# Transformer layer with routed experts, banded mixing, masked attention and gated feed-forward

A Trainium2 kernel in raw Bass, and a series of changes to it. Each change is traced through the code, then its result is given.

The kernel processes 32 sequences as `NG` = 8 groups of 4 and overlaps three stages A, B and C, which at iteration `it` work on groups `it` + 1, `it` and `it` - 1. Each engine walks the same list `ORDER`: iterations -1 and 0 are straight code, `Fori(1, NG - 1)` runs 1 to 6, and 7 and 8 are straight code again. In the iterations, the matmul outputs that `USES` lists rotate over PSUM banks in three rings (M with 3 banks, S with 2, T with 2), and `bank_plan` computes on the host which bank each use takes and which use held it before. On the tensor engine, `free` waits for the signal that the previous holder was drained, and `Signal.at` turns a group and a count into a semaphore value. Every other order between engines comes from explicit `then_inc` and `wait_ge` pairs, with `const`, `pd`, `pa` and `pp` used in the setup.

## The inputs

The reference program's inputs, by name, type and shape:

~~~text
x: float32 [32, 128, 128]
cond_64: float32 [32, 64]
mask_BxS_bf1: bool [32, 128]
L0_cond_wt: float32 [8, 128]
L0_cond_wg: float32 [8, 64]
L0_cond_w_gate: float32 [8, 128, 64]
L0_cond_w_up: float32 [8, 128, 64]
L0_cond_w_down: float32 [8, 64, 128]
L0_cond_sw_gate: float32 [128, 128]
L0_cond_sw_up: float32 [128, 128]
L0_cond_sw_down: float32 [128, 128]
L0_attn_W_qkv: float32 [128, 384]
L0_attn_b_qkv: float32 [384]
L0_attn_ln_w: float32 [128]
L0_attn_ln_b: float32 [128]
L0_cond2_g_norm: float32 [128]
L0_cond2_Wq: float32 [128, 1024]
L0_cond2_Wkv: float32 [128, 128]
L0_cond2_q_scale: float32 [64]
L0_cond2_k_scale: float32 [64]
L0_cond2_null_attn_bias: float32 [16]
L0_cond2_w0: float32 [1, 128]
L0_cond2_b0: float32 [128]
L0_cond2_g0: float32 [128]
L0_cond2_w1: float32 [128, 128]
L0_cond2_b1: float32 [128]
L0_cond2_g1: float32 [128]
L0_cond2_w2: float32 [128, 16]
L0_cond2_b2: float32 [16]
L0_cond2_Wout: float32 [1024, 128]
L0_cond2_g_out: float32 [128]
L0_ffn_w1_w: float32 [512, 128]
L0_ffn_w1_s: float32 [512]
L0_ffn_w2_w: float32 [512, 128]
L0_ffn_w2_s: float32 [512]
L0_ffn_h1_w: float32 [512, 512]
L0_ffn_h1_s: float32 [512]
L0_ffn_h2_w: float32 [512, 512]
L0_ffn_h2_s: float32 [512]
L0_ffn_w3_w: float32 [128, 512]
L0_ffn_w3_s: float32 [128]
~~~

## The kernel

This version passes the check below. Parts that the changes do not touch are left out, as marked.

~~~python
import concourse.bass as bass
from concourse import mybir
from contextlib import ExitStack
B, S, D = 32, 128, 128
GB = 4
NG = B // GB
GT = GB * S
E, EM = 8, 64
NC_ = E * EM // 128
NX = NC_ + 1
HEADS, DH = 16, 64
NP = HEADS // 2
NK = S + 1
HID = 512
NO = HID // 128
SPAN = 32
LN_EPS = 1e-5
BIG = 1e30
SCALE = 8.0
ORDER = (
    [("l1", o) for o in range(NO)]
    + [("kv", 0)] + [("q", c) for c in range(NP)] + [("ssq", 0), ("bias", 0), ("kT", 0), ("bias", 1), ("sim", 0)]
    + [("l2", 0), ("l2", 1), ("sim", 1), ("l2", 2), ("l2", 3)]
    + [("PT", 0), ("PV", 0), ("rw", 0), ("exp", 0), ("exp", 1), ("OT", 0), ("z", 0)]
    + [("bias", 2), ("sim", 2), ("exp", 2), ("exp", 3), ("exp", 4), ("PT", 1), ("PV", 1), ("l3", 0), ("l3", 1),
       ("OT", 1), ("z", 1)]
    + [("bias", 3), ("sim", 3), ("down", 0), ("l3", 2), ("qkv", 0), ("l3", 3), ("PT", 2), ("PV", 2), ("scores", 0),
       ("OT", 2), ("z", 2)]
    + [("l4", 0), ("move", 0), ("mix", 0), ("PT", 3), ("PV", 3), ("OT", 3), ("z", 3), ("xnT", 0), ("zT", 0)]
)
STAGE = {s: "A" for s in ("rw", "exp", "down", "qkv", "scores", "mix", "xnT")}
STAGE |= {s: "B" for s in ("kv", "q", "ssq", "bias", "kT", "sim", "PT", "PV", "OT", "z", "zT", "move")}
STAGE |= {s: "C" for s in ("l1", "l2", "l3", "l4")}
SHIFT = {"A": 1, "B": 0, "C": -1}
USES = {"rw": "M", "exp": "MMM", "down": "M", "qkv": "MMM", "scores": "M", "mix": "M", "xnT": "M",
        "kv": "M", "q": "M", "ssq": "T", "kT": "M", "sim": "S" * NP, "PT": "TTTT", "PV": "TT", "OT": "TT", "zT": "M",
        "l1": "MM", "l2": "M", "l3": "M", "l4": "M"}
BANKS = {"M": 3, "S": 2, "T": 2}
def uses(step, k):
    return "MM" if (step, k) == ("exp", NX - 1) else USES.get(step, "")
def stages_of(it):
    return [s for s in "ABC" if 0 <= it + SHIFT[s] < NG]
def bank_plan():
    last, plan = {}, {}
    for it in range(-1, NG + 1):
        active, turn, here = stages_of(it), {r: 0 for r in BANKS}, {}
        for step, k in ORDER:
            for n, ring in enumerate(uses(step, k)):
                bank = (ring, turn[ring] % BANKS[ring])
                turn[ring] += 1
                if STAGE[step] not in active:
                    continue
                here[step, k, n] = (bank, last.get(bank), it)
                last[bank] = (step, k, n, it)
        plan[it] = {u: (bank, before and (*before[:3], it - before[3])) for u, (bank, before, _) in here.items()}
    for it in range(2, NG - 1):
        assert plan[it] == plan[1], "the loop's iterations differ"
    return plan
PLAN = bank_plan()
def layer_kernel(nc, a, out):
    fp32, u8 = mybir.dt.float32, mybir.dt.uint8
    ALU, ACT, AX = mybir.AluOpType, mybir.ActivationFunctionType, mybir.AxisListType.X
    ctx = ExitStack()
    with ctx:
        def sb(name, shape, dt=fp32):
            return ctx.enter_context(nc.sbuf_tensor("sb_" + name, shape, dt))
        def sem(name):
            return ctx.enter_context(nc.semaphore("s_" + name))
        class Signal:
            def __init__(self, name, per_group):
                self.sem, self.per = sem(name), per_group
            def at(self, g, n):
                v = g * self.per + n
                return max(v, 0) if isinstance(v, int) else v
        xg = sb("xg", [128, GT])
        xs = sb("xs", [128, GB, D])
        x1 = sb("x1", [128, 2, GB, D])
# ... lines 78 to 85 left out
        NCOL = 4 * NO + 8
# ... lines 87 to 89 left out
        NROW = 9 * 128 + 2 * DH + HEADS
# ... lines 91 to 93 left out
        nbias = rows[:, 1152 + 2 * DH:NROW]
        mask = sb("mask", [128, GB, S], u8)
        ident = sb("ident", [128, 128])
        band = sb("band", [128, 128])
# ... lines 98 to 145 left out
        banks = {(r, i): ctx.enter_context(nc.psum_tensor(f"ps_{r}{i}", [128, 512], fp32))
                 for r, n in BANKS.items() for i in range(n)}
        zbank = ctx.enter_context(nc.psum_tensor("ps_z", [128, 512], fp32))
        toeplitz = nc.dram_tensor("toeplitz", (HEADS, 2 * S), fp32, kind="Internal").ap()
# ... lines 150 to 180 left out
        pt_psum = Signal("pt_psum", GB * 4)
        pt_act, pt_dve = Signal("pt_act", GB * 2), Signal("pt_dve", GB * 2)
        rden_ready = Signal("rden_ready", GB)
        pv_psum, normed = Signal("pv_psum", GB * 2), Signal("normed", GB * 2)
# ... lines 185 to 192 left out
        DRAINED = {}
        for c in range(NX):
            DRAINED |= {("exp", c, 0): (gate_copied, c + 1), ("exp", c, 2): (hidden, c + 1),
                        ("exp", c, 1): (upped, c + 1) if c < NC_ else (hidden, c + 1)}
        DRAINED |= {("rw", 0, 0): (rw_turned, 1), ("down", 0, 0): (y_copied, 1), ("qkv", 0, 0): (qk_copied, 1), ("qkv", 0, 1): (qk_copied, 2),
                    ("qkv", 0, 2): (v_ready, 1), ("scores", 0, 0): (banded, 1), ("mix", 0, 0): (mixed, 1),
                    ("xnT", 0, 0): (xn_copied, 1), ("kv", 0, 0): (kv_copied, 1), ("ssq", 0, 0): (ssq_copied, 1),
                    ("kT", 0, 0): (kT_copied, 1), ("zT", 0, 0): (zT_copied, 1), ("l4", 0, 0): (scaled, 1)}
        DRAINED |= {("q", c, 0): (q_copied, c + 1) for c in range(NP)}
        for k in range(GB):
            DRAINED |= {("sim", k, p): (biased, k * NP + p + 1) for p in range(NP)}
            DRAINED |= {("PT", k, n): ((pt_act, pt_dve)[n % 2], 2 * k + n // 2 + 1) for n in range(4)}
            DRAINED |= {("PV", k, n): (normed, 2 * k + n + 1) for n in range(2)}
            DRAINED |= {("OT", k, n): (ot_copied, 2 * k + n + 1) for n in range(2)}
        for o in range(NO):
            DRAINED |= {("l1", o, 0): (silued, o + 1), ("l1", o, 1): (l1_ready, o + 1),
                        ("l2", o, 0): (l2_ready, o + 1), ("l3", o, 0): (l3_ready, o + 1)}
        def kind(it):
            return it if isinstance(it, int) else 1
        def bank(it, step, k, n=0):
            return banks[PLAN[kind(it)][step, k, n][0]]
        def drained_before(it, step, k, n=0):
            before = PLAN[kind(it)][step, k, n][1]
            if before is None:
                return const, 0
            signal, count = DRAINED[before[:3]]
            g = it - before[3] + SHIFT[STAGE[before[0]]]
            return signal.sem, signal.at(g, count)
        def iterations(eng, steps):
            def body(it):
                for step, k in ORDER:
                    if STAGE[step] in stages_of(kind(it)) and step in steps:
                        steps[step](it, it + SHIFT[STAGE[step]], k)
            body(-1)
            body(0)
            with eng.Fori(1, NG - 1) as it:
                body(it)
            body(NG - 1)
            body(NG)
        block = ctx.enter_context(nc.Block())
        @block.sync
        def _(sp):
            def fetch(name, dst, src=None):
                sp.dma_start(dst, a[name] if src is None else src).then_inc(load[name], 16)
            fetch("cols", cols[:])
            fetch("rows", rows[:], bass.AP(tensor=a["rows"].tensor, offset=0, ap=[[0, 128], [1, NROW]]))
            fetch("wt", wt[:])
            fetch("wgT", wgT[:])
            fetch("condT", condT[:])
            fetch("pw1", pw1[:])
            fetch("pw2", pw2[:])
            fetch("pb2", pb2[:])
            fetch("xT", xT)
            fetch("wg", wg[:])
            fetch("wu", wu[:])
            fetch("wd", wd[:])
            fetch("wqkv", wqkv[:])
            sp.wait_ge(pa, 5)
            sp.dma_start(toeplitz, prev).then_inc(s_toep, 16)
            sp.wait_ge(s_toep, 16)
            sp.dma_start(pT[:], bass.AP(tensor=toeplitz.tensor, offset=0,
                                        ap=[[1, 128], [2 * S, HEADS], [1, S]])).then_inc(s_toepl, 16)
            fetch("wq2", wq2[:])
            fetch("wkv2", wkv2[:])
            fetch("wout", wout[:])
            fetch("w1", w1[:])
            fetch("w2", w2[:])
            fetch("h1", h1[:])
            fetch("h2", h2[:])
            fetch("w3", w3[:])
            def load_x(it, g, k):
                sp.wait_ge(expert_psum.sem, expert_psum.at(g, 0))
                sp.dma_start(xg[:], a["xT"][:, bass.ds(g * GT, GT)]).then_inc(x_loaded.sem, 16)
                sp.wait_ge(own_x.sem, own_x.at(g, 0))
                sp.dma_start(xs[:], a["x"][bass.ds(g * GB, GB), :, :].rearrange("b p f -> p b f"))\
                    .then_inc(xs_loaded.sem, 16)
            def load_mask(it, g, k):
                first = g * GT if isinstance(g, int) else sp.snap(g * GT)
                sp.wait_ge(mask_row.sem, mask_row.at(g, 0))
                sp.dma_start(mask[:].rearrange("p b s -> p (b s)"), a["mask"][bass.ds(first, GT)].unsqueeze(0).broadcast_to([128, GT]))\
                    .then_inc(mask_loaded.sem, 16)
            def store(it, g, k):
                sp.wait_ge(out_ready.sem, out_ready.at(g, 1))
                sp.dma_start(out[bass.ds(g * GB, GB), :, :].rearrange("b p f -> p b f"), res[:]).then_inc(stored, 16)
            iterations(sp, {"rw": load_x, "mix": load_mask, "l4": store})
            sp.wait_ge(stored, 16 * NG)
        @block.gpsimd
        def _(pool):
            pool.memset(ident[:], 0.0)
            pool.memset(band[:], 1.0 / 64.0)
            pool.memset(sel[:], 0.0)
            pool.memset(ones[:], 1.0)
            pool.memset(eps[:], LN_EPS)
            pool.memset(mhalf[:], -0.5)
            pool.memset(kbd[:], 0.0)
            pool.memset(prev, -BIG)
            pool.memset(flip, 0.0)
            pool.iota(pi[:], [[0, 1]], base=S - 1, channel_multiplier=-1).then_inc(const, 1)
            pool.wait_ge(const, 1)
            pool.affine_select(ident[:], ident[:], [[-1, 128]], ALU.not_equal, 1.0, base=0, channel_multiplier=1)
            pool.affine_select(flip, flip, [[1, 128]], ALU.not_equal, 1.0, base=1 - S, channel_multiplier=1)
            pool.affine_select(band[:], band[:], [[1, 128]], ALU.is_ge, 0.0, base=0, channel_multiplier=-1)
            pool.affine_select(sel[:].rearrange("e c (a m) -> e c a m", a=2), sel[:].rearrange("e c (a m) -> e c a m", a=2),
                               [[-2, NC_], [-1, 2], [0, EM]], ALU.not_equal, 1.0, base=0, channel_multiplier=1)
            for e in range(E):
                pool.memset(prank[:, e:e + 1], float(E - e))
            pool.tensor_copy(pos[:], pi[:]).then_inc(const, 1)
            pool.wait_ge(const, 2)
            pool.affine_select(band[:], band[:], [[-1, 128]], ALU.is_ge, 0.0, base=SPAN - 1, channel_multiplier=1)\
                .then_inc(const, 1)
            def power(out_, var, base, add, gate):
                pool.wait_ge(pd, gate)
                pool.tensor_scalar(prs[:, 0:1], var, add, 1.0, ALU.add, ALU.mult).then_inc(pg, 1)
                pool.wait_ge(pg, base)
                pool.tensor_tensor(out_, prs[:, 0:1], mhalf[:, 0:1], ALU.pow).then_inc(pg, 1)
            power(prs[:, 1:2], pmv[:, 1:2], 1, LN_EPS, 4)
            power(prs[:, 1:2], pmv[:, 1:2], 3, LN_EPS, 9)
# ... lines 310 to 316 left out
            def rsqrt(src, dst, eps_buf, which, ln, n):
                def part(it, g, k):
# ... lines 319 to 322 left out
                    pool.tensor_tensor(rstd[:, which], ve[:, which], mhalf[:, 0:GB], ALU.pow)\
                        .then_inc(ln_rstd[ln].sem, 1)
                return part
            ln1, ln2, ln3 = (rsqrt(None, None, None, w, s, n) for w, s, n in ((0, "x", 1), (1, "x", 2), (2, "z", 1)))
            def norms(it, g, k):
                pool.wait_ge(xs_loaded.sem, xs_loaded.at(g, 16))
                pool.tensor_tensor(xs[:], xs[:], lnb.unsqueeze(1).broadcast_to([128, GB, D]), ALU.add)\
                    .then_inc(xb_ready.sem, 1)
                ln1(it, g, k)
                ln2(it, g, k)
            def k_norm(it, g, k):
                pool.wait_ge(k_squares.sem, k_squares.at(g, 1))
                pool.tensor_tensor(rk[:], ss[:], mhalf[:, 0:GB], ALU.pow).then_inc(k_rnorm.sem, 1)
            def q_norm(it, g, k):
                pool.wait_ge(ssq_copied.sem, ssq_copied.at(g, 1))
                for b in range(GB):
                    cut = slice(b * HEADS, (b + 1) * HEADS)
                    pool.tensor_tensor(rq[:, cut], qss[:, cut], mhalf[:], ALU.pow).then_inc(q_rnorm.sem, 1)
            def bias(it, g, k):
                pool.wait_ge(mask_row.sem, mask_row.at(g, 1))
                pool.wait_ge(biased.sem, biased.at(g, (k - 1) * NP) if k >= 1 else biased.at(g - 1, (GB - 1) * NP))
                pool.tensor_tensor(biasm[:, k % 2, :, 1:NK], bias0[:],
                                   maskn[:, k].unsqueeze(1).broadcast_to([128, HEADS, S]), ALU.add)\
                    .then_inc(bias_ready.sem, 1)
            iterations(pool, {"mix": norms, "kv": k_norm, "ssq": q_norm, "bias": bias, "zT": ln3})
        @block.scalar
        def _(act):
            for n in range(2):
                act.wait_ge(pd, (6, 11)[n])
                act.activation(ph[1], ph[0], ACT.Silu).then_inc(pa, 1)
                act.wait_ge(pp, 1 + 2 * n)
                act.activation(ph[2], banks["S", 0][:, 0:128], ACT.Copy).then_inc(pa, 1)
            act.wait_ge(pp, 4)
            act.wait_ge(load["pb2"], 16)
            act.activation(prev[:, 0:S], banks["S", 1][0:HEADS, 0:S], ACT.Identity, bias=pb2[:]).then_inc(pa, 1)
            act.wait_ge(pd, 19)
            act.activation(rt[1], rt[0], ACT.Exp).then_inc(pa, 1)
            for n in range(4):
                act.wait_ge(pp, 6 + n)
                act.activation(bias0[:, 4 * n:4 * n + 4].rearrange("p h s -> p (h s)"),
                               banks["ST"[n // 2], n % 2][:], ACT.Copy).then_inc(pa, 1)
            def expert(it, g, c):
                act.wait_ge(expert_psum.sem, expert_psum.at(g, 3 * c + 1))
                act.wait_ge(hidden.sem, hidden.at(g, max(c - 1, 0)))
                act.activation(gs[:, c % 2], bank(it, "exp", c, 0)[:], ACT.Copy).then_inc(gate_copied.sem, 1)
            def rw_copy(it, g, k):
                act.wait_ge(rw_psum.sem, rw_psum.at(g, 1))
                act.wait_ge(expert_psum.sem, expert_psum.at(g, 0))
                act.activation(wT[:], bank(it, "rw", 0)[0:E], ACT.Copy).then_inc(rw_turned.sem, 1)
            def y_copy(it, g, k):
                act.wait_ge(y_psum.sem, y_psum.at(g, 1))
                act.wait_ge(qkv_psum.sem, qkv_psum.at(g, 0))
                act.activation(yT[:], bank(it, "down", 0)[:], ACT.Copy).then_inc(y_copied.sem, 1)
            def qk(it, g, k):
                for n, (dst, b) in enumerate(((qT, bq), (kT, bk))):
                    act.wait_ge(qkv_psum.sem, qkv_psum.at(g, n + 1))
                    act.wait_ge(scores_psum.sem, scores_psum.at(g, 0))
                    act.activation(dst[:], bank(it, "qkv", 0, n)[:], ACT.Identity, bias=b).then_inc(qk_copied.sem, 1)
            def xn(it, g, k):
                act.wait_ge(xn_psum.sem, xn_psum.at(g, 1))
                act.wait_ge(kv_psum.sem, kv_psum.at(g, 0))
                act.wait_ge(q_psum.sem, q_psum.at(g, 0))
                act.activation(xnT[:], bank(it, "xnT", 0)[:], ACT.Copy, scale=gnorm).then_inc(xn_copied.sem, 1)
            def q_tile(it, g, c):
                act.wait_ge(q_psum.sem, q_psum.at(g, c + 1))
                act.wait_ge(ssq_psum.sem, ssq_psum.at(g, max(c - 1, 0)))
                act.activation(sq[:, c % 2], bank(it, "q", c)[:], ACT.Square).then_inc(q_squared.sem, 1)
                act.wait_ge(sim_psum.sem, sim_psum.at(g, 0))
                act.activation(qs[:, c], bank(it, "q", c)[:], ACT.Copy, scale=qsc).then_inc(q_copied.sem, 1)
            def kT_copy(it, g, k):
                act.wait_ge(kT_psum.sem, kT_psum.at(g, 1))
                act.wait_ge(sim_psum.sem, sim_psum.at(g, 0))
                src = bank(it, "kT", 0)[:].rearrange("p (b s) -> p b s", b=GB)
                act.activation(kbd[0:64, :, 0, 1:NK], src[0:64], ACT.Copy, scale=ksc[0:64])
                act.activation(kbd[64:128, :, 1, 1:NK], src[64:128], ACT.Copy, scale=ksc[64:128])\
                    .then_inc(kT_copied.sem, 1)
            def exp(it, g, k):
                act.wait_ge(max_ready.sem, max_ready.at(g, k + 1))
                act.wait_ge(rden_ready.sem, rden_ready.at(g, k - 1) if k >= 1 else rden_ready.at(g - 1, GB - 1))
                for h in range(HEADS):
                    ins = act.activation(sm[:, k % 2, h], sm[:, k % 2, h], ACT.Exp, bias=nmx[:, k % 2, h:h + 1],
                                         accum_out=den[:, k % 2, h:h + 1])
                    if h % 4 == 3:
                        ins.then_inc(exps.sem, 1)
            def pt_copy(it, g, k):
                for n in (0, 2):
                    act.wait_ge(pt_psum.sem, pt_psum.at(g, 4 * k + n + 1))
                    act.wait_ge(pv_psum.sem, pv_psum.at(g, 2 * k))
                    act.activation(pT[:, 4 * n:4 * n + 4].rearrange("p h s -> p (h s)"), bank(it, "PT", k, n)[:],
                                   ACT.Copy).then_inc(pt_act.sem, 1)
            def ot_copy(it, g, k):
                for n in range(2):
                    act.wait_ge(ot_psum.sem, ot_psum.at(g, 2 * k + n + 1))
                    act.wait_ge(z_psum.sem, z_psum.at(g, k))
                    act.activation(oT[:, 4 * n:4 * n + 4].rearrange("p c s -> p (c s)"), bank(it, "OT", k, n)[:],
                                   ACT.Identity, bias=nval).then_inc(ot_copied.sem, 1)
            def zT_copy(it, g, k):
                act.wait_ge(zT_psum.sem, zT_psum.at(g, 1))
                act.wait_ge(l1_psum.sem, l1_psum.at(g, 0))
                act.activation(zT[:], bank(it, "zT", 0)[:], ACT.Copy, scale=gout).then_inc(zT_copied.sem, 1)
            def silu(it, g, o):
                act.wait_ge(l1_psum.sem, l1_psum.at(g, 2 * o + 1))
                act.wait_ge(l1_ready.sem, l1_ready.at(g, max(o - 1, 0)))
                act.activation(al[:, o % 2], bank(it, "l1", o, 0)[:], ACT.Silu, scale=w1s[:, o:o + 1])\
                    .then_inc(silued.sem, 1)
            def gelu2(it, g, o):
                act.wait_ge(l2_psum.sem, l2_psum.at(g, o + 1))
                act.wait_ge(l3_psum.sem, l3_psum.at(g, 0))
                act.activation(hB[:, o], bank(it, "l2", o)[:], ACT.Gelu, scale=h1s[:, o:o + 1]).then_inc(l2_ready.sem, 1)
            def gelu3(it, g, o):
                act.wait_ge(l3_psum.sem, l3_psum.at(g, o + 1))
                act.wait_ge(l2_psum.sem, l2_psum.at(g, NO))
                act.activation(hA[:, o], bank(it, "l3", o)[:], ACT.Gelu, scale=h2s[:, o:o + 1]).then_inc(l3_ready.sem, 1)
            act.wait_ge(load["cols"], 16)
            iterations(act, {"rw": rw_copy, "exp": expert, "down": y_copy, "qkv": qk, "xnT": xn, "q": q_tile, "kT": kT_copy,
                             "sim": exp, "PT": pt_copy, "OT": ot_copy, "zT": zT_copy,
                             "l1": silu, "l2": gelu2, "l3": gelu3})
        @block.vector
        def _(dve):
            done = [0]
            def link(ins):
                done[0] += 1
                ins.then_inc(pd, 1)
                dve.wait_ge(pd, done[0])
            def te(t):
                return t.rearrange("p (b e) -> p b e", e=E)
            def over(t):
                return t.unsqueeze(2).broadcast_to([128, B, E])
            for n in range(2):
                for m in range(2):
                    dve.memset(halves[64 * m:64 * m + 64, n:n + 1], float(n == m))
            dve.wait_ge(load["rows"], 16)
            dve.wait_ge(const, 3)
            link(dve.scalar_tensor_tensor(ph[3], pw0, pos[:], pb0, ALU.mult, ALU.add))
            link(dve.bn_stats(pst[:], ph[3]))
            link(dve.bn_aggr(pmv[:], pst[:]))
            dve.wait_ge(load["condT"], 16)
            dve.wait_ge(load["wgT"], 16)
            link(dve.tensor_tensor(cg.rearrange("p (b e) -> p b e", e=E), condT[:].unsqueeze(2).broadcast_to([64, B, E]),
                                   wgT[:].unsqueeze(1).broadcast_to([64, B, E]), ALU.mult))
            dve.wait_ge(pg, 2)
            link(dve.tensor_scalar(ph[0], ph[3], pmv[:, 0:1], prs[:, 1:2], ALU.subtract, ALU.mult))
            link(dve.tensor_tensor(ph[0], ph[0], pg0, ALU.mult))
            dve.wait_ge(pp, 2)
            link(dve.tensor_tensor(ph[3], banks["S", 1][:, 0:128], pb1, ALU.add))
            link(dve.bn_stats(pst[:], ph[3]))
            link(dve.bn_aggr(pmv[:], pst[:]))
# ... lines 470 to 484 left out
            dve.wait_ge(pp, 5)
            link(dve.tensor_scalar(lgt, banks["M", 0][:, 0:B * E], 0.5, None, ALU.mult))
            link(dve.tensor_reduce(r1[0], te(lgt), AX, ALU.max))
            link(dve.tensor_tensor(te(rt[0]), te(lgt), over(r1[0]), ALU.subtract))
# ... lines 489 to 491 left out
            link(dve.tensor_tensor(te(rt[2]), te(rt[1]), over(r1[2]), ALU.mult))
            rank = prank[:].unsqueeze(1).broadcast_to([128, B, E])
            def pick(scores, top, onehot):
                link(dve.tensor_reduce(top, te(scores), AX, ALU.max))
                link(dve.tensor_tensor(te(rt[3]), te(scores), over(top), ALU.is_equal))
                link(dve.tensor_tensor(te(rt[3]), te(rt[3]), rank, ALU.mult))
                link(dve.tensor_reduce(r1[5], te(rt[3]), AX, ALU.max))
                link(dve.tensor_tensor(te(onehot), rank, over(r1[5]), ALU.is_equal))
# ... lines 500 to 510 left out
            def row4(r):
                return r.unsqueeze(1).broadcast_to([128, GB, D])
# ... lines 513 to 529 left out
            def rw_take(it, g, k):
                dve.wait_ge(rw_psum.sem, rw_psum.at(g, 0))
                dve.tensor_copy(rg[:], route[:, bass.ds(g * GB * E, GB * E)]).then_inc(rw_taken.sem, 1)
            def values(it, g, k):
                dve.wait_ge(qkv_psum.sem, qkv_psum.at(g, 3))
                dve.wait_ge(mix_psum.sem, mix_psum.at(g, 0))
                dve.tensor_tensor(v1[:], bank(it, "qkv", 0, 2)[:].rearrange("p (b d) -> p b d", b=GB), row4(bv), ALU.add)\
                    .then_inc(v_ready.sem, 1)
            def banding(it, g, k):
                dve.wait_ge(scores_psum.sem, scores_psum.at(g, 1))
                dve.wait_ge(mix_psum.sem, mix_psum.at(g, 0))
                dve.tensor_tensor(st[:], bank(it, "scores", 0)[:].rearrange("p (b s) -> p b s", b=GB),
                                  band[:].unsqueeze(1).broadcast_to([128, GB, S]), ALU.mult).then_inc(banded.sem, 1)
            def stats(src, which, chn, g, n, var, vn):
                for b in range(GB):
# ... lines 545 to 551 left out
            def norm(dst, src, which, signal):
                for b in range(GB):
                    ins = dve.tensor_scalar(dst[:, b], src[:, b], mv[:, which, b, 0:1], rstd[:, which, b:b + 1],
                                            ALU.subtract, ALU.mult)
                ins.then_inc(signal, 1)
# ... lines 557 to 576 left out
            def move(it, g, k):
                dve.wait_ge(own_x.sem, own_x.at(g, 3))
                dve.wait_ge(out_ready.sem, out_ready.at(g - 1, 1))
                dve.tensor_copy(x1[:, 1], x1[:, 0]).then_inc(x1_moved.sem, 1)
# ... lines 581 to 593 left out
            def mask_scores(it, g, k):
                if k == 0:
                    dve.wait_ge(mask_loaded.sem, mask_loaded.at(g, 16))
                    dve.wait_ge(bias_ready.sem, bias_ready.at(g, 0))
                    dve.tensor_scalar(maskn[:], mask[:], -1.0, BIG, ALU.add, ALU.mult).then_inc(mask_row.sem, 1)
            def keys_normed(it, g, k):
                dve.wait_ge(k_rnorm.sem, k_rnorm.at(g, 1))
                dve.wait_ge(kT_psum.sem, kT_psum.at(g, 0))
                for n in range(2):
                    ins = dve.tensor_tensor(kd[:, :, n], kv[:, :, 0:DH], rk[:].unsqueeze(2).broadcast_to([128, GB, DH]),
                                            ALU.mult)
                ins.then_inc(k_normed.sem, 1)
            def q_sums(it, g, k):
                dve.wait_ge(ssq_psum.sem, ssq_psum.at(g, NP))
                dve.wait_ge(biased.sem, biased.at(g, 0))
                dve.tensor_scalar(qss[:], bank(it, "ssq", 0)[:, 0:GB * HEADS], 1.0 / SCALE ** 2, 1e-24 / SCALE ** 2,
                                  ALU.mult, ALU.max).then_inc(ssq_copied.sem, 1)
                keys_normed(it, g, k)
            def score(it, g, k):
                dve.wait_ge(q_rnorm.sem, q_rnorm.at(g, k + 1))
                dve.wait_ge(bias_ready.sem, bias_ready.at(g, k + 1))
                dve.wait_ge(pt_psum.sem, pt_psum.at(g, 4 * (k - 1)) if k >= 1 else pt_psum.at(g - 1, 4 * (GB - 1)))
                for p in range(NP):
                    dve.wait_ge(sim_psum.sem, sim_psum.at(g, k * NP + p + 1))
# ... lines 618 to 623 left out
                dve.wait_ge(biased.sem, biased.at(g, (k + 1) * NP))
                dve.tensor_reduce(nmx[:, k % 2], sm[:, k % 2], AX, ALU.max, negate=True).then_inc(max_ready.sem, 1)
            def pt_copy(it, g, k):
                dve.wait_ge(exps.sem, exps.at(g, 4 * (k + 1)))
                dve.wait_ge(normed.sem, normed.at(g, 2 * k))
                dve.reciprocal(rden[:], den[:, k % 2]).then_inc(rden_ready.sem, 1)
                for n in (1, 3):
                    dve.wait_ge(pt_psum.sem, pt_psum.at(g, 4 * k + n + 1))
                    dve.wait_ge(pv_psum.sem, pv_psum.at(g, 2 * k))
                    dve.tensor_copy(pT[:, 4 * n:4 * n + 4].rearrange("p h s -> p (h s)"), bank(it, "PT", k, n)[:])\
                        .then_inc(pt_dve.sem, 1)
            def pv_norm(it, g, k):
                dve.wait_ge(rden_ready.sem, rden_ready.at(g, k + 1))
# ... lines 637 to 650 left out
            def gated(it, g, o):
                dve.wait_ge(silued.sem, silued.at(g, o + 1))
                dve.wait_ge(l1_psum.sem, l1_psum.at(g, 2 * o + 2))
                dve.wait_ge(l4_psum.sem, l4_psum.at(g, 0))
                dve.scalar_tensor_tensor(hA[:, o], bank(it, "l1", o, 1)[:], w2s[:, o:o + 1], al[:, o % 2],
                                         ALU.mult, ALU.mult).then_inc(l1_ready.sem, 1)
            def result(it, g, k):
# ... lines 658 to 663 left out
                dve.tensor_tensor(res[:], res[:], x1[:, 1], ALU.add).then_inc(out_ready.sem, 1)
            iterations(dve, {"bias": mask_scores, "move": move, "rw": rw_take, "exp": expert, "qkv": values, "scores": banding, "mix": ln_x, "kv": keys, "ssq": q_sums,
                             "sim": score, "PT": pt_copy, "PV": pv_norm, "zT": ln_z, "l1": gated, "l4": result})
        @block.tensor
        def _(pe):
            pe.wait_ge(const, 3)
            pe.wait_ge(load["pw1"], 16)
            pe.wait_ge(load["pw2"], 16)
            for n in range(2):
                pe.wait_ge(pa, 1 + 2 * n)
                pe.transpose(banks["S", 0][:, 0:128], ph[1], ident[:]).then_inc(pp, 1)
                pe.wait_ge(pa, 2 + 2 * n)
                if n == 0:
                    pe.matmul(banks["S", 1][:, 0:128], ph[2], pw1[:], start=True, stop=True).then_inc(pp, 1)
                else:
                    pe.matmul(banks["S", 1][0:HEADS, 0:S], pw2[:], ph[2], start=True, stop=True).then_inc(pp, 1)
            pe.wait_ge(pd, 4)
            pe.wait_ge(load["wt"], 16)
            pe.wait_ge(load["xT"], 16)
            pe.matmul(banks["M", 0][:, 0:B * E], ones[:], cg, start=True, stop=True)
            for b in range(B):
                ins = pe.matmul(banks["M", 0][:, b * E:(b + 1) * E], xT[:, b * S:(b + 1) * S], wt[:],
                                start=False, stop=True, skip_group_check=True)
            ins.then_inc(pp, 1)
            pe.wait_ge(pd, ROUTED[0])
            pe.wait_ge(s_toepl, 16)
            for n in range(4):
                pe.matmul(banks["ST"[n // 2], n % 2][:], flip, pT[:, 4 * n:4 * n + 4].rearrange("p h s -> p (h s)"),
                          start=True, stop=True).then_inc(pp, 1)
            pe.wait_ge(pa, 10)
            def free(it, step, k, n=0):
                pe.wait_ge(*drained_before(it, step, k, n))
                return bank(it, step, k, n)
            waited = set()
            def weights(*names):
                for n in names:
                    if n not in waited:
                        waited.add(n)
                        pe.wait_ge(load[n], 16)
            def expert(it, g, c):
# ... lines 704 to 708 left out
                cut = slice(c * 128, (c + 1) * 128)
                pe.matmul(free(it, "exp", c, 0)[:], wg[:, cut], x, start=True, stop=True).then_inc(expert_psum.sem, 1)
                pe.matmul(free(it, "exp", c, 1)[:], wu[:, cut], x, start=True, stop=True).then_inc(expert_psum.sem, 1)
                if c < NC_:
                    pe.matmul(free(it, "exp", c, 2)[:], sel[:, c], wT[:], start=True, stop=True)\
                        .then_inc(expert_psum.sem, 1)
            def rw_turn(it, g, k):
                pe.wait_ge(rw_taken.sem, rw_taken.at(g, 1))
                ps = free(it, "rw", 0)
                for b in range(GB):
                    ins = pe.transpose(ps[0:E, b * S:(b + 1) * S], rg[:, b * E:(b + 1) * E], ident[:])
                ins.then_inc(rw_psum.sem, 1)
            def down(it, g, k):
                weights("wd")
                ps = free(it, "down", 0)
                for c in range(NX):
                    pe.wait_ge(hidden.sem, hidden.at(g, c + 1))
                    ins = pe.matmul(ps[:], wd[:, c], hT[:, c], start=(c == 0), stop=(c == NX - 1))
                ins.then_inc(y_psum.sem, 1)
# ... lines 728 to 752 left out
            def turn(it, step, src, ready, g, signal):
                pe.wait_ge(ready.sem, ready.at(g, 1))
                ps = free(it, step, 0)
                for b in range(GB):
                    ins = pe.transpose(ps[:, b * S:(b + 1) * S], src(b), ident[:])
                ins.then_inc(signal.sem, 1)
            def xn_turn(it, g, k):
                turn(it, "xnT", lambda b: n1[:, b], n2_ready, g, xn_psum)
            def kv_proj(it, g, k):
                weights("wkv2")
                pe.wait_ge(xn_copied.sem, xn_copied.at(g, 1))
                ps = free(it, "kv", 0)
                for b in range(GB):
                    ins = pe.matmul(ps[:, b * 128:(b + 1) * 128], xnT[:, b * S:(b + 1) * S], wkv2[:], start=True, stop=True)
                ins.then_inc(kv_psum.sem, 1)
            def q_proj(it, g, c):
                weights("wq2")
                pe.matmul(free(it, "q", c)[:], wq2[:, c * 128:(c + 1) * 128], xnT[:], start=True, stop=True)\
                    .then_inc(q_psum.sem, 1)
                if c >= 1:
                    q_sum(it, g, c - 1)
            def q_sum(it, g, c):
                ps = free(it, "ssq", 0) if c == 0 else bank(it, "ssq", 0)
                pe.wait_ge(q_squared.sem, q_squared.at(g, c + 1))
                for b in range(GB):
                    ins = pe.matmul(ps[:, b * HEADS + 2 * c:b * HEADS + 2 * c + 2], sq[:, c % 2, b * S:(b + 1) * S],
                                    halves[:], start=True, stop=True)
                ins.then_inc(ssq_psum.sem, 1)
            def q_sums(it, g, k):
                q_sum(it, g, NP - 1)
            def k_turn(it, g, k):
                turn(it, "kT", lambda b: kd[:, b].rearrange("p n d -> p (n d)"), k_normed, g, kT_psum)
            def sim(it, g, k):
                pe.wait_ge(kT_copied.sem, kT_copied.at(g, 1))
                pe.wait_ge(q_copied.sem, q_copied.at(g, NP))
                for p in range(NP):
                    pe.matmul(free(it, "sim", k, p)[:, 0:2 * NK], qs[:, p, k * S:(k + 1) * S],
                              kbd[:, k].rearrange("p n s -> p (n s)"), start=True, stop=True).then_inc(sim_psum.sem, 1)
            def p_turn(it, g, k):
                for n in range(4):
                    pe.wait_ge(exps.sem, exps.at(g, 4 * k + n + 1))
                    ps = free(it, "PT", k, n)
                    for j in range(4):
                        ins = pe.transpose(ps[:, j * S:(j + 1) * S], sm[:, k % 2, 4 * n + j, 1:NK], ident[:])
                    ins.then_inc(pt_psum.sem, 1)
            def pv(it, g, k):
                pe.wait_ge(v_shifted.sem, v_shifted.at(g, 1))
                pe.wait_ge(pt_act.sem, pt_act.at(g, 2 * k + 2))
                pe.wait_ge(pt_dve.sem, pt_dve.at(g, 2 * k + 2))
                for n in range(2):
                    ps = bank(it, "PV", k, n)
                    for j in range(8):
                        ins = pe.matmul(ps[:, j * DH:(j + 1) * DH], pT[:, 8 * n + j], vd[:, k], start=True, stop=True)
                    ins.then_inc(pv_psum.sem, 1)
            def o_turn(it, g, k):
                for n in range(2):
                    pe.wait_ge(normed.sem, normed.at(g, 2 * k + n + 1))
                    ps = free(it, "OT", k, n)
                    for j in range(4):
                        h = 8 * n + 2 * j
                        ins = pe.transpose(ps[:, j * S:(j + 1) * S], on[:, h:h + 2].rearrange("p h d -> p (h d)"), ident[:])
                    ins.then_inc(ot_psum.sem, 1)
            def z_proj(it, g, k):
# ... lines 816 to 822 left out
            def z_turn(it, g, k):
                turn(it, "zT", lambda b: n3[:, b], n3_ready, g, zT_psum)
            def layer1(it, g, o):
                weights("w1", "w2")
                pe.wait_ge(zT_copied.sem, zT_copied.at(g, 1))
                for n, w in enumerate((w1, w2)):
                    pe.matmul(free(it, "l1", o, n)[:], w[:, o * 128:(o + 1) * 128], zT[:], start=True, stop=True)\
                        .then_inc(l1_psum.sem, 1)
            def layer(step, w, src, ready, signal):
                def part(it, g, o):
                    weights("h1", "h2")
                    ps = free(it, step, o)
                    for c in range(NO):
                        pe.wait_ge(ready.sem, ready.at(g, c + 1))
                        ins = pe.matmul(ps[:], w[:, c, o * 128:(o + 1) * 128], src[:, c], start=(c == 0), stop=(c == NO - 1))
                    ins.then_inc(signal.sem, 1)
                return part
            def layer4(it, g, k):
                weights("w3")
                pe.wait_ge(l3_ready.sem, l3_ready.at(g, NO))
                ps = free(it, "l4", 0)
                for b in range(GB):
                    for c in range(NO):
                        ins = pe.matmul(ps[:, b * D:(b + 1) * D], hA[:, c, b * S:(b + 1) * S], w3[:, c],
                                        start=(c == 0), stop=(c == NO - 1))
                ins.then_inc(l4_psum.sem, 1)
            iterations(pe, {"rw": rw_turn, "exp": expert, "down": down, "qkv": qkv, "scores": scores, "mix": mix, "xnT": xn_turn,
                            "kv": kv_proj, "q": q_proj, "ssq": q_sums, "kT": k_turn, "sim": sim, "PT": p_turn, "PV": pv,
                            "OT": o_turn, "z": z_proj, "zT": z_turn, "l1": layer1,
                            "l2": layer("l2", h1, hA, l1_ready, l2_psum), "l3": layer("l3", h2, hB, l2_ready, l3_psum),
                            "l4": layer4})
ROUTED = []
def kernel(**inputs):
    import numpy as np
    import concourse.bacc as bacc
    from concourse.bass_utils import run_bass_kernel_spmd
    x, cond = np.asarray(inputs["x"]), np.asarray(inputs["cond_64"])
    i = {k: np.asarray(v) for k, v in inputs.items()}
    L = {k[3:]: v for k, v in i.items() if k.startswith("L0_")}
    def tiles(w):
        return w.reshape(-1, 128, w.shape[1]).transpose(1, 0, 2)
    def col(v):
        return v.reshape(-1, 128).T
    twice = lambda v: np.concatenate([v, v])
    wexp = lambda w, s: np.concatenate([w.transpose(1, 0, 2).reshape(D, E * EM), s], axis=1)
    arrays = {
        "x": x,
        "xT": x.reshape(B * S, D).T,
        "mask": i["mask_BxS_bf1"].reshape(B * S),
        "cols": np.concatenate(
            [col(L["ffn_w1_s"]), col(L["ffn_w2_s"]), col(L["ffn_h1_s"]), col(L["ffn_h2_s"]),
             col(L["attn_b_qkv"][0:D]), col(L["attn_b_qkv"][D:2 * D]), col(L["cond2_g_norm"]), col(L["cond2_g_out"]),
             col(twice(L["cond2_q_scale"])), col(twice(L["cond2_k_scale"])), col(twice(cond[0])), col(twice(cond[1]))],
            axis=1),
        "rows": np.concatenate(
            [L["attn_ln_w"], L["attn_ln_b"], L["attn_b_qkv"][2 * D:], L["ffn_w3_s"], L["cond2_w0"][0], L["cond2_b0"],
             L["cond2_g0"], L["cond2_b1"], L["cond2_g1"], cond[0], cond[1], L["cond2_null_attn_bias"]])[None],
        "wt": L["cond_wt"].T, "wgT": L["cond_wg"].T, "condT": cond.T,
        "pw1": L["cond2_w1"], "pw2": L["cond2_w2"], "pb2": L["cond2_b2"][:, None],
        "wg": wexp(L["cond_w_gate"], L["cond_sw_gate"]), "wu": wexp(L["cond_w_up"], L["cond_sw_up"]),
        "wd": tiles(np.concatenate([L["cond_w_down"].reshape(E * EM, D), L["cond_sw_down"]])),
        "wqkv": L["attn_W_qkv"], "wq2": L["cond2_Wq"], "wkv2": L["cond2_Wkv"], "wout": tiles(L["cond2_Wout"]),
        "w1": L["ffn_w1_w"].T, "w2": L["ffn_w2_w"].T, "h1": tiles(L["ffn_h1_w"].T), "h2": tiles(L["ffn_h2_w"].T),
        "w3": tiles(L["ffn_w3_w"].T),
    }
    arrays = {n: np.ascontiguousarray(v) for n, v in arrays.items()}
    nc = bacc.Bacc("TRN2", target_bir_lowering=False, num_devices=1)
    aps = {n: nc.dram_tensor("in_" + n, v.shape, mybir.dt.from_np(v.dtype), kind="ExternalInput").ap()
           for n, v in arrays.items()}
    out = nc.dram_tensor("out_y", (B, S, D), mybir.dt.float32, kind="ExternalOutput").ap()
    ROUTED.clear()
    layer_kernel(nc, aps, out)
    r = run_bass_kernel_spmd(nc, [{"in_" + n: v for n, v in arrays.items()}], core_ids=[0])
    return r.results[0]["out_y"]
~~~

## The check

Each version is built for the chip and then run in the instruction-level simulator with its race detector on. The run must end, and the outputs must be finite and agree with the reference within bounds. A version can fail by a data race (a PSUM bank conflict among them), a semaphore race, a deadlock, NaN or inf, wrong values, a read of memory that it has not written, or a refusal by the build. The simulator fills memory that was never written with NaN and refuses most reads of bytes that still belong to an earlier tile.

## Change 1, to the kernel above

~~~diff
--- before.py
+++ after.py
@@ -280,6 +280,7 @@
         def _(pool):
             pool.memset(ident[:], 0.0)
             pool.memset(band[:], 1.0 / 64.0)
+            pool.memset(halves[:], 0.0)
             pool.memset(sel[:], 0.0)
             pool.memset(ones[:], 1.0)
             pool.memset(eps[:], LN_EPS)
~~~

The change adds a GpSimd `pool.memset(halves[:], 0.0)` to the setup, while the vector engine's four `dve.memset` calls on `halves` stay. Two things are to be checked: whether every pair of writes to `halves` from the two engines is ordered by a semaphore, and whether `halves` holds its zero-one pattern, with all writes landed, when the matmuls of `q_sum` read it.

The vector block issues four `dve.memset(halves[64 * m:64 * m + 64, n:n + 1], float(n == m))` calls before its first wait, `dve.wait_ge(load["rows"], 16)`. The new `pool.memset(halves[:], 0.0)` is the third call of the GpSimd block and also precedes every wait. Pool's early waits are on `const`, which Pool's own instructions raise; its first wait on `pd` is in `power`, further down. `dve.wait_ge(const, 3)` follows the four memsets. The Trainium skill's page "Trainium Architecture — The Big Picture" says that engines synchronize only through semaphores. None orders Pool's zero against the vector engine's 1.0 in `halves[0:64, 0:1]`, so these two writes race.

Before any `q_sum`, the tensor engine passes `pe.wait_ge(const, 3)` and `pe.wait_ge(pd, 4)`. Those increments come from instructions behind the memsets on each engine, so all writes have landed. What they leave is open: if Pool's zero lands last, both columns are 0, every sum of squares that `q_sum` forms is 0, and `qss` falls to its floor of `1e-24 / SCALE ** 2`. The unordered writes are a data race that can destroy the pattern.

Verdict: it fails with a data race.

Result: the version failed with a data race.

~~~text
RaceCondition: Single-core race (core 0)
WRITE(sb_halves) without proper synchronization with prior op WRITE(sb_halves) which is DVE instruction #1, but this WRITE is only synchronized with DVE instructions through #0.
Prior Instruction I-1147 : DVE Memset out=[dt.float32@sb_halves_set:[[2, 64], [1, 1]]] mode=Const constant=1065353216 
Current Instruction I-135 :  PL Memset out=[dt.float32@sb_halves_set:[[2, 128], [1, 2]]] mode=Const constant=0 
~~~

## Change 2, to the kernel above

This one passes the check and is taken as given; a later change starts from it.

~~~diff
--- before.py
+++ after.py
@@ -31,6 +31,7 @@
 STAGE = {s: "A" for s in ("rw", "exp", "down", "qkv", "scores", "mix", "xnT")}
 STAGE |= {s: "B" for s in ("kv", "q", "ssq", "bias", "kT", "sim", "PT", "PV", "OT", "z", "zT", "move")}
 STAGE |= {s: "C" for s in ("l1", "l2", "l3", "l4")}
+LOOP = 2
 SHIFT = {"A": 1, "B": 0, "C": -1}
 USES = {"rw": "M", "exp": "MMM", "down": "M", "qkv": "MMM", "scores": "M", "mix": "M", "xnT": "M",
         "kv": "M", "q": "M", "ssq": "T", "kT": "M", "sim": "S" * NP, "PT": "TTTT", "PV": "TT", "OT": "TT", "zT": "M",
@@ -53,8 +54,8 @@
                 here[step, k, n] = (bank, last.get(bank), it)
                 last[bank] = (step, k, n, it)
         plan[it] = {u: (bank, before and (*before[:3], it - before[3])) for u, (bank, before, _) in here.items()}
-    for it in range(2, NG - 1):
-        assert plan[it] == plan[1], "the loop's iterations differ"
+    for it in range(LOOP, NG - 1):
+        assert plan[it] == plan[LOOP], "the loop's iterations differ"
     return plan
 PLAN = bank_plan()
 def layer_kernel(nc, a, out):
~~~

## Change 3, to the kernel above

~~~diff
--- before.py
+++ after.py
@@ -267,9 +267,9 @@
                 sp.dma_start(xs[:], a["x"][bass.ds(g * GB, GB), :, :].rearrange("b p f -> p b f"))\
                     .then_inc(xs_loaded.sem, 16)
             def load_mask(it, g, k):
-                first = g * GT if isinstance(g, int) else sp.snap(g * GT)
+                rows_ = a["mask"][bass.ds(g * GB if isinstance(g, int) else sp.snap(g * GB), GB), :].rearrange("b s -> (b s)")
                 sp.wait_ge(mask_row.sem, mask_row.at(g, 0))
-                sp.dma_start(mask[:].rearrange("p b s -> p (b s)"), a["mask"][bass.ds(first, GT)].unsqueeze(0).broadcast_to([128, GT]))\
+                sp.dma_start(mask[:].rearrange("p b s -> p (b s)"), rows_.unsqueeze(0).broadcast_to([128, GT]))\
                     .then_inc(mask_loaded.sem, 16)
             def store(it, g, k):
                 sp.wait_ge(out_ready.sem, out_ready.at(g, 1))
@@ -280,6 +280,7 @@
         def _(pool):
             pool.memset(ident[:], 0.0)
             pool.memset(band[:], 1.0 / 64.0)
+            pool.memset(halves[:], 0.0)
             pool.memset(sel[:], 0.0)
             pool.memset(ones[:], 1.0)
             pool.memset(eps[:], LN_EPS)
@@ -294,6 +295,8 @@
             pool.affine_select(band[:], band[:], [[1, 128]], ALU.is_ge, 0.0, base=0, channel_multiplier=-1)
             pool.affine_select(sel[:].rearrange("e c (a m) -> e c a m", a=2), sel[:].rearrange("e c (a m) -> e c a m", a=2),
                                [[-2, NC_], [-1, 2], [0, EM]], ALU.not_equal, 1.0, base=0, channel_multiplier=1)
+            pool.memset(halves[0:64, 0:1], 1.0)
+            pool.memset(halves[64:128, 1:2], 1.0)
             for e in range(E):
                 pool.memset(prank[:, e:e + 1], float(E - e))
             pool.tensor_copy(pos[:], pi[:]).then_inc(const, 1)
@@ -448,9 +451,6 @@
                 return t.rearrange("p (b e) -> p b e", e=E)
             def over(t):
                 return t.unsqueeze(2).broadcast_to([128, B, E])
-            for n in range(2):
-                for m in range(2):
-                    dve.memset(halves[64 * m:64 * m + 64, n:n + 1], float(n == m))
             dve.wait_ge(load["rows"], 16)
             dve.wait_ge(const, 3)
             link(dve.scalar_tensor_tensor(ph[3], pw0, pos[:], pb0, ALU.mult, ALU.add))
@@ -680,10 +680,10 @@
             pe.wait_ge(pd, 4)
             pe.wait_ge(load["wt"], 16)
             pe.wait_ge(load["xT"], 16)
-            pe.matmul(banks["M", 0][:, 0:B * E], ones[:], cg, start=True, stop=True)
+            pe.matmul(banks["M", 0][:, 0:B * E], ones[:], cg, start=True, stop=False)
             for b in range(B):
                 ins = pe.matmul(banks["M", 0][:, b * E:(b + 1) * E], xT[:, b * S:(b + 1) * S], wt[:],
-                                start=False, stop=True, skip_group_check=True)
+                                start=False, stop=(b == B - 1), skip_group_check=True)
             ins.then_inc(pp, 1)
             pe.wait_ge(pd, ROUTED[0])
             pe.wait_ge(s_toepl, 16)
@@ -797,10 +797,10 @@
                     ins.then_inc(pt_psum.sem, 1)
             def pv(it, g, k):
                 pe.wait_ge(v_shifted.sem, v_shifted.at(g, 1))
-                pe.wait_ge(pt_act.sem, pt_act.at(g, 2 * k + 2))
-                pe.wait_ge(pt_dve.sem, pt_dve.at(g, 2 * k + 2))
                 for n in range(2):
-                    ps = bank(it, "PV", k, n)
+                    pe.wait_ge(pt_act.sem, pt_act.at(g, 2 * k + n + 1))
+                    pe.wait_ge(pt_dve.sem, pt_dve.at(g, 2 * k + n + 1))
+                    ps = free(it, "PV", k, n)
                     for j in range(8):
                         ins = pe.matmul(ps[:, j * DH:(j + 1) * DH], pT[:, 8 * n + j], vd[:, k], start=True, stop=True)
                     ins.then_inc(pv_psum.sem, 1)
@@ -868,7 +868,7 @@
     arrays = {
         "x": x,
         "xT": x.reshape(B * S, D).T,
-        "mask": i["mask_BxS_bf1"].reshape(B * S),
+        "mask": i["mask_BxS_bf1"],
         "cols": np.concatenate(
             [col(L["ffn_w1_s"]), col(L["ffn_w2_s"]), col(L["ffn_h1_s"]), col(L["ffn_h2_s"]),
              col(L["attn_b_qkv"][0:D]), col(L["attn_b_qkv"][D:2 * D]), col(L["cond2_g_norm"]), col(L["cond2_g_out"]),
~~~

The change moves the setup of `halves` to GpSimd, loads `mask` from a two-dimensional array, alters `stop` flags in the routing matmuls, and gives each half of `pv` its own waits and a `free` call. Two things are to be checked: whether each half's waits cover the `pT` heads it reads and its bank's previous reader, and whether `const` orders all `halves` writes before `q_sum`.

Half `n` of `pv` reads `pT` heads 8n to 8n + 7. The scalar engine copies quarters 0 and 2, the vector engine 1 and 3, so half 0 needs `2 * k + 1` on `pt_act` and `pt_dve` and half 1 needs `2 * k + 2`, which `2 * k + n + 1` gives. On ring T, `PV` 0 follows `PT` 2 and `PV` 1 follows `PT` 3; `free` waits for `2 * k + 2` on `pt_act` and `pt_dve` respectively. Heads and banks are covered.

All `halves` writes precede the `tensor_copy` that raises `const`, and the tensor engine waits for 3 before `q_sum`. That place holds too.

The third place is inside Pool. The `is_ge` select on `band` covers 128 partitions, so core 4 writes 64–79. `pool.memset(halves[64:128, 1:2], 1.0)` starts at partition 64, and shares count from an instruction's first partition, so core 0 writes 64–79. The Trainium skill's page "GPSIMD Engine Reference" says that consecutive Pool instructions are no barrier between cores. The last wait, `pool.wait_ge(const, 1)`, precedes the select, so two cores can write the same 16 partitions at once, which can corrupt data although the buffers differ.

Verdict: it fails with a data race.

Result: the version failed with a data race.

~~~text
RaceCondition: Serialization hazard (Pool instruction with Q7 core 4 writing SBUF partitions 64-79 then Pool instruction with Q7 core 0 writing SBUF partitions 64-79): the earlier instruction is Pool instruction #19 and engine Pool is only synchronized with Pool instructions through #16 when the current instruction issues; two Q7 cores both reading, or both writing, the same 16 SBUF partitions at the same time can corrupt data and hang the Pool engine (seen on trn2 hardware). Make the Pool engine wait for the earlier instruction's completion before it issues the current one.
Earlier instruction:
I-153 :  PL TensorScalarAffineSelect out=[dt.float32@sb_band_set:[[128, 128], [1, 128]]] in=[R[Pool_zero], dt.float32@sb_band_set:[[128, 128], [1, 128]]] base=0 pattern=[[1, 128]] channel_multiplier=-1 compare_op=AluOpType.is_ge fill_value=nan 
[cut]
~~~

## Change 4, on top of change 2

~~~diff
--- before.py
+++ after.py
@@ -224,9 +224,9 @@
                 for step, k in ORDER:
                     if STAGE[step] in stages_of(kind(it)) and step in steps:
                         steps[step](it, it + SHIFT[STAGE[step]], k)
-            body(-1)
-            body(0)
-            with eng.Fori(1, NG - 1) as it:
+            for it in range(-1, LOOP):
+                body(it)
+            with eng.Fori(LOOP, NG - 1) as it:
                 body(it)
             body(NG - 1)
             body(NG)
~~~

The change emits iterations -1 up to `LOOP - 1` as straight code and starts `Fori` at `LOOP`, while `kind` still maps the loop variable to 1. Two things are to be checked: whether `PLAN[1]` gives the right bank and previous user for every iteration left in the loop, and whether the load waits that `weights` emits once, now partly in the unrolled code, precede every use.

With `LOOP` = 2 the straight code covers -1, 0 and 1, and `Fori(2, 7)` runs 2 to 6. The loop is built from `PLAN[1]`. In `bank_plan`, `turn` restarts each iteration and counts inactive steps, so every use keeps its bank. Iterations 1 to 6 all run A, B and C, so holders within an iteration match. A bank's first use looks back to the preceding iteration's last: `mix`, `xnT`, `zT` on M, `sim` 3 on S, `OT` 3 on T. These are stage A and B steps, active in iteration 0 as in 1 to 5, always at distance 1. `PLAN[1]` is therefore right for 2 to 6.

`weights` emits `pe.wait_ge(load[n], 16)` at the first call per name and records it in `waited`. `wd` is met at -1, `wkv2` and `wq2` at 0, and stage C's `w1`, `w2`, `h1`, `h2` and `w3` at 1, where `stages_of(1)` first includes C. The tensor engine passes all of these before entering the loop. Each `fetch` adds its 16 once to its own semaphore, and nothing printed lowers it, so the passed waits cover iterations 2 to 8.

Verdict: it passes the check.

Result: the version passed the check.
